# A change to a kernel

A Trainium2 kernel in Tile for eight cores. Each change is traced through the code before it is run; then its result is given, and at the end why.

## The inputs

From the reference program:

~~~python
kernel_name = 'mk_hybrid_d1_jaxref_r4_1f7057'
~~~

The reference program's inputs, by name, type and shape, before any split over the cores:

~~~text
L0_attn_a_x: bfloat16 [16, 512, 256]
L0_attn_a_Wq: bfloat16 [256, 256]
L0_attn_a_bq: bfloat16 [256]
L0_attn_a_Wk: bfloat16 [256, 256]
L0_attn_a_bk: bfloat16 [256]
L0_attn_a_Wv: bfloat16 [256, 256]
L0_attn_a_bv: bfloat16 [256]
L0_attn_a_Wo: bfloat16 [256, 256]
L0_attn_a_bo: bfloat16 [256]
L0_attn_b_Wqkv: bfloat16 [256, 768]
L0_attn_b_Wo: bfloat16 [256, 256]
L0_ffn_g_info: bfloat16 [12, 2, 256]
L0_ffn_W_qkv: bfloat16 [256, 768]
L0_ffn_W_proj: bfloat16 [256, 256]
L0_ffn_b_proj: bfloat16 [256]
~~~

## The kernel

This version passes the check below.

~~~python
import ml_dtypes
import numpy as np
import concourse.bass as bass
import concourse.tile as tile
from concourse import mybir
BF = mybir.dt.bfloat16
F32 = mybir.dt.float32
ALU = mybir.AluOpType
ACTF = mybir.ActivationFunctionType
AX = mybir.AxisListType
NT = 4
H = 16
EPS = 1e-5
VW = 17
def input_shard_spec():
    return {"L0_attn_a_x": (("core_a", "core_b", "hbm"), None, None)}
def _tables():
    p = np.arange(128)
    t = {}
    ident = np.eye(128, dtype=np.float32)
    keep = (p[:, None] <= p[None, :]).astype(np.float32)
    cap = np.where(keep > 0, 3e38, 0.0).astype(np.float32)
    ind = np.zeros((128, 2, 16), np.float32)
    for c in range(2):
        ind[p, c, 8 * c + p // 16] = 1.0
    indp = np.zeros((128, 4, 16), np.float32)
    for j in range(4):
        indp[p, j, 4 * j + p // 32] = (p % 32 < 16).astype(np.float32)
    eo = np.zeros((128, 2), np.float32)
    eo[:, 0] = (p % 32 < 16)
    eo[:, 1] = (p % 32 >= 16)
    inv = 1.0 / 10000.0 ** (np.arange(0, 16, 2, dtype=np.float64) / 16)
    ang = np.arange(512)[None, :] * inv[p % 8][:, None]
    expand = np.zeros((128, 4, 128), np.float32)
    for h in range(16):
        expand[h, h // 4, 32 * (h % 4) + 16] = 1.0
    bfpack = np.concatenate(
        [ident, cap, ind.reshape(128, -1), indp.reshape(128, -1), -0.5 * indp.reshape(128, -1),
         expand.reshape(128, -1)], axis=1
    )
    f32pack = np.concatenate([np.cos(ang), np.sin(ang), ident, eo], axis=1)
    t["bf"] = bfpack.astype(ml_dtypes.bfloat16)
    t["f32"] = f32pack.astype(np.float32)
    return t
class K:
    pass
def kernel(tc: tile.TileContext, ins: dict, outs: list) -> None:
    nc = tc.nc
    with (
        tc.tile_pool(name="cst", bufs=1) as cst,
        tc.tile_pool(name="wk", bufs=2) as wk,
        tc.tile_pool(name="pp", bufs=31) as pp,
    ):
        _emit(tc, ins, outs, cst, wk, pp)
def _emit(tc, ins, outs, cst, wk, pp):
    nc = tc.nc
    E = mybir.EngineType
    k = K()
    tabs = _tables()
    bft_d = nc.inline_tensor(tabs["bf"], name="tab_bf")
    f32t_d = nc.inline_tensor(tabs["f32"], name="tab_f32")
    xsrc = ins["L0_attn_a_x"]
    xin = [cst.tile([128, NT, 256], BF, name=f"xin{b}") for b in range(2)]
    xv = xsrc[0].rearrange("(t p) c -> p t c", p=128)
    bft = cst.tile([128, tabs["bf"].shape[1]], BF, name="bft")
    nc.sync.dma_start(out=xin[0][:, 0:2], in_=xv[:, 0:2])
    nc.scalar.dma_start(out=bft[:], in_=bft_d[:, :])
    nc.sync.dma_start(out=xin[0][:, 2:4], in_=xv[:, 2:4])
    x32 = [cst.tile([128, NT, 256], F32, name=f"x32_{b}") for b in range(2)]
    raw = x32[1][:].rearrange("p t c -> p (t c)").bitcast(BF).rearrange("p (i o c) -> p i o c", i=4, o=2)
    wnames = ["Wq", "Wk", "Wv", "Wo"]
    def loadraw(i, eng):
        eng.dma_start(
            out=raw[:, i], in_=ins["L0_attn_a_" + wnames[i]][:, :].rearrange("(o p) c -> p o c", p=128)
        )
    rows = cst.tile([1, 3, 256], BF, name="rows")
    loadraw(1, nc.scalar)
    loadraw(0, nc.sync)
    for i, n in enumerate(["L0_attn_a_bq", "L0_attn_a_bk"]):
        nc.scalar.dma_start(out=rows[:, i, :], in_=ins[n][:].rearrange("(o c) -> o c", o=1))
    loadraw(2, nc.sync)
    loadraw(3, nc.sync)
    bc = cst.tile([128, 3, 256], BF, name="bc")
    for i, n in enumerate(["L0_attn_a_bv", "L0_attn_a_bo", "L0_ffn_b_proj"]):
        nc.sync.dma_start(out=bc[:, i, :], in_=ins[n][:].rearrange("(o c) -> o c", o=1).to_broadcast([128, 256]))
    nc.sync.dma_start(out=xin[1][:], in_=xsrc[1].rearrange("(t p) c -> p t c", p=128))
    nc.sync.dma_start(out=rows[:, 2, :], in_=ins["L0_ffn_g_info"][0, 0:1, :])
    f32t = cst.tile([128, tabs["f32"].shape[1]], F32, name="f32t")
    def loadw(nm, cols):
        w = cst.tile([128, 2, cols], BF, name="w" + nm)
        nc.sync.dma_start(out=w[:], in_=ins["L0_" + nm][:, :].rearrange("(o p) c -> p o c", p=128))
        return w
    wf = loadw("ffn_W_qkv", 768)
    wfo = loadw("ffn_W_proj", 256)
    nc.sync.dma_start(out=f32t[:], in_=f32t_d[:, :])
    wb = loadw("attn_b_Wqkv", 768)
    wbo = loadw("attn_b_Wo", 256)
    ident = bft[:, 0:128]
    cap = bft[:, 128:256]
    ind = bft[:, 256:288].rearrange("p (c h) -> p c h", c=2)
    indp = bft[:, 288:352].rearrange("p (c h) -> p c h", c=4)
    indl = bft[:, 352:416].rearrange("p (c h) -> p c h", c=4)
    expand = bft[0:16, 416:928].rearrange("p (j m) -> p j m", j=4)
    cosT = f32t[:, 0:512]
    sinT = f32t[:, 512:1024]
    identf = f32t[:, 1024:1152]
    eo = f32t[:, 1152:1154]
    mhalf = cst.tile([128, 16], F32, name="mhalf")
    nc.gpsimd.memset(mhalf[:], -0.5)
    zer = cst.tile([16, 1], F32, name="zer")
    nc.gpsimd.memset(zer[:], 0.0)
    ones = cst.tile([1, 128], BF, name="ones")
    nc.gpsimd.memset(ones[:], 1.0)
    ones2 = cst.tile([2, 128], F32, name="ones2")
    nc.gpsimd.memset(ones2[:], 1.0)
    brow = cst.tile([1, 2, H, 32], BF, name="brow")
    nc.gpsimd.memset(brow[:], 0.0)
    nc.gpsimd.memset(brow[:, 1, :, 16:17], 1.0)
    nc.gpsimd.tensor_copy(brow[:, :, :, 0:16], rows[:, 0:2, :].rearrange("o s (h d) -> o s h d", h=H))
    warm = cst.tile([1, 2], F32, name="warm")
    nc.scalar.activation(warm[:, 0:1], zer[0:1, :], ACTF.Exp)
    wT = {
        n: cst.tile([128, 2, H, 32] if i < 2 else [128, 2, 256], BF, name="T" + n) for i, n in enumerate(wnames)
    }
    for n in ("Wq", "Wk"):
        nc.gpsimd.memset(wT[n][:, :, :, 16:32], 0.0)
    def mm(shape, dt, name):
        return k.pmm.tile(shape, dt, tag="mm", name=name)
    def w_transpose(i):
        n = wnames[i]
        ps = mm([128, 2, 256], BF, "psw")
        for ic in range(2):
            for oc in range(2):
                nc.tensor.transpose(
                    ps[:, ic, oc * 128 : (oc + 1) * 128], raw[:, i, oc, ic * 128 : (ic + 1) * 128], ident
                )
        if i < 2:
            nc.scalar.copy(wT[n][:, :, :, 0:16], ps[:].rearrange("p i (h d) -> p i h d", h=H))
        elif i == 2:
            nc.vector.tensor_copy(wT[n][:], ps[:])
        else:
            nc.vector.tensor_copy(wT[n][:], ps[:])
    xcur = [xin[0], xin[1]]
    rstash = cst.tile([128, 768], F32, name="rstash")
    bqk = cst.tile([128, 2, 4], F32, name="bqk")
    wbr = cst.tile([128, 2, 512], BF, name="wbr")
    gq = cst.tile([128, 2, 16], BF, name="gq")
    roff = [0]
    def WAIT(ns):
        return (None, ns)
    def MM(n, cols):
        return (n * max(27, cols / 2.4 + 2.5), n * cols)
    def layernorm_T(b, s, evac):
        x = xcur[b]
        st = wk.tile([128, NT, 6], F32, tag="st", name="st")
        mv = wk.tile([128, NT, 2], F32, tag="mv", name="mv")
        rs = wk.tile([128, NT, 2], F32, tag="rs", name="rs")
        xn = wk.tile([128, NT, 256], BF, tag="xn", name="xn")
        s.xT = wk.tile([128, 2, 512], BF, tag="xT", name="xT")
        def stats(t0):
            for t in (t0, t0 + 1):
                nc.vector.bn_stats(st[:, t, :], x[:, t, :])
            for t in (t0, t0 + 1):
                nc.vector.bn_aggr(mv[:, t, :], st[:, t, :])
            nc.vector.tensor_scalar_add(rs[:, t0 : t0 + 2, 1], mv[:, t0 : t0 + 2, 1], EPS)
            nc.gpsimd.tensor_tensor(rs[:, t0 : t0 + 2, 0], rs[:, t0 : t0 + 2, 1], mhalf[:, 0:2], op=ALU.pow)
        def norm(t0, eng=nc.vector):
            for t in (t0, t0 + 1):
                eng.tensor_scalar(
                    xn[:, t, :], x[:, t, :], mv[:, t, 0:1], rs[:, t, 0:1], op0=ALU.subtract, op1=ALU.mult
                )
        def rest(t0, done=False):
            if not done:
                norm(t0)
            ps = mm([128, 2, 256], BF, "psx")
            for t in range(2):
                for c in range(2):
                    nc.tensor.transpose(
                        ps[:, c, t * 128 : (t + 1) * 128], xn[:, t0 + t, c * 128 : (c + 1) * 128], ident
                    )
            evac(s.xT[:, :, t0 * 128 : (t0 + 2) * 128], ps[:])
        rest.norm = norm
        return stats, rest
    def proj_T(xT, w, col, name):
        ps = mm([128, 512], F32, name)
        for c in range(2):
            nc.tensor.matmul(ps[:], w[:, c, col : col + 128], xT[:, c, :], start=c == 0, stop=c == 1)
        return ps
    def vproj(s, w, col, dst, bias=None):
        for t0 in (0, 2):
            ps = mm([128, 2, 256], F32, "psv")
            for t in range(2):
                for c in range(2):
                    nc.tensor.matmul(
                        ps[:, t, :], s.xT[:, c, (t0 + t) * 128 : (t0 + t + 1) * 128], w[:, c, col : col + 256],
                        start=c == 0, stop=c == 1,
                    )
            d = dst[:, t0 : t0 + 2, 0:H, 0:16]
            src = ps[:].rearrange("p t (h d) -> p t h d", h=H)
            if bias is None:
                nc.vector.tensor_copy(d, src)
            else:
                for t in range(2):
                    nc.vector.tensor_tensor(
                        d[:, t], src[:, t], bias.rearrange("p (h d) -> p h d", h=H), op=ALU.add
                    )
            yield MM(4, 256)
    def valloc():
        va = wk.tile([128, NT, H + 1, VW], BF, tag="va", name="va")
        nc.gpsimd.memset(va[:, :, 0:H, 16:17], 1.0)
        nc.gpsimd.memset(va[:, :, H, :], 0.0)
        return va
    class Shift:
        def __init__(self):
            self.prod = [pp.tile([128, 3, 512], BF, tag="P", name="prod") for _ in range(4)]
            self.pk = wk.tile([16, 512], F32, tag="pk", name="pk", bufs=1)
            self.u = wk.tile([16, 512], F32, tag="u", name="u", bufs=1)
            self.crow = wk.tile([16, 512], BF, tag="crow", name="crow", bufs=1)
        def norm(self, i):
            ps = mm([16, 512], F32, "psn")
            for j in range(4):
                nc.tensor.matmul(
                    ps[:], (indl if i == 2 else indp)[:, j, :], self.prod[j][:, i, :], start=j == 0, stop=j == 3
                )
            return ps
        def kmax(self):
            ps = self.norm(0)
            nc.vector.tensor_tensor_scan(
                self.pk[:], ps[:], zer[:].to_broadcast([16, 512]), 0.0, op0=ALU.max, op1=ALU.max
            )
        def root(self):
            ps = self.norm(1)
            pk, ui = self.pk, self.u[:].bitcast(mybir.dt.int32)
            nc.vector.tensor_tensor(pk[:], pk[:], ps[:], op=ALU.mult)
            nc.vector.tensor_scalar(ui, pk[:].bitcast(mybir.dt.int32), 1, None, op0=ALU.logical_shift_right)
            nc.vector.tensor_scalar(ui, ui, float(0x1FBD1DF5), None, op0=ALU.add)
        def row(self):
            ps = self.norm(2)
            nc.vector.scalar_tensor_tensor(self.crow[:], self.u[:], -0.4, ps[:], op0=ALU.mult, op1=ALU.add)
    def padded(s):
        s.q = wk.tile([128, 4, 512], BF, tag="q4", name="q4")
        s.k = wk.tile([128, 4, 512], BF, tag="k4", name="k4")
        s.qk = lambda quad, g: (s.k[32 * g : 32 * g + 32, quad, :], s.q[32 * g : 32 * g + 32, quad, :])
        s.hq = lambda quad, g: 4 * quad + g
    def prologue(s, s1):
        stats, rest = layernorm_T(0, s, nc.scalar.copy)
        stats1, rest1 = layernorm_T(1, s1, nc.vector.tensor_copy)
        spin = wk.tile([128, 512], BF, tag="xT", name="spin")
        nc.vector.memset(spin[:], 0.0)
        def warm_pe(n):
            ps = mm([128, 512], F32, "spin")
            for _ in range(n):
                nc.tensor.matmul(ps[:], spin[:, 0:128], spin[:], start=True, stop=True)
        warm_pe(7)
        stats(0)
        stats(2)
        w_transpose(1)
        w_transpose(0)
        warm_pe(4)
        ps = mm([128, 8], F32, "psb")
        for i in range(2):
            for j in range(4):
                nc.tensor.matmul(
                    ps[:, 4 * i + j : 4 * i + j + 1],
                    brow[:, i, 4 * j : 4 * j + 4, :].rearrange("o h d -> o (h d)"), ones[:, 0:1],
                    start=True, stop=True,
                )
        nc.scalar.copy(bqk[:].rearrange("p a j -> p (a j)"), ps[:])
        rest(0)
        rest(2)
        warm_pe(3)
        stats1(0)
        rest1.norm(0, nc.gpsimd)
        stats1(2)
        rest1.norm(2, nc.gpsimd)
        padded(s)
        padded(s1)
        sh = Shift()
        def proj(ps, n, j, s=s):
            w = wT[n][:].rearrange("p i h d -> p i (h d)")
            for c in range(2):
                nc.tensor.matmul(
                    ps, w[:, c, j * 128 : (j + 1) * 128], s.xT[:, c, :], start=c == 0, stop=c == 1
                )
        def second(n, i, dst):
            for j in range(4):
                ps = mm([128, 512], F32, "psk")
                proj(ps[:], n, j, s1)
                nc.scalar.activation(dst[:, j, :], ps[:], ACTF.Identity, bias=bqk[:, i, j : j + 1])
        for j in range(4):
            ps = mm([128, 512], F32, "psk")
            proj(ps[:], "Wk", j)
            nc.scalar.activation(s.k[:, j, :], ps[:], ACTF.Identity, bias=bqk[:, 1, j : j + 1])
            nc.vector.tensor_tensor(sh.prod[j][:, 0], s.k[:, j], s.k[:, j], op=ALU.mult)
        qps = [k.pmm.tile([128, 512], F32, tag="q", name="psq") for _ in range(4)]
        for j in range(4):
            proj(qps[j][:], "Wq", j)
        rest1(0, True)
        rest1(2, True)
        sh.kmax()
        for j in range(4):
            bcol = bqk[:, 0, j : j + 1]
            if j == 3:
                nc.vector.tensor_scalar_add(s.q[:, j, :], qps[j][:], bcol)
            else:
                nc.scalar.activation(s.q[:, j, :], qps[j][:], ACTF.Identity, bias=bcol)
            for i in (2, 3) if j == 3 else (j - 1,) if j else ():
                nc.vector.tensor_tensor(sh.prod[i][:, 1], s.q[:, i], s.q[:, i], op=ALU.mult)
                e = nc.vector if i == 3 else nc.gpsimd
                e.tensor_tensor(sh.prod[i][:, 2], s.q[:, i], s.k[:, i], op=ALU.mult)
        second("Wk", 1, s1.k)
        sh.root()
        second("Wq", 0, s1.q)
        sh.row()
        for j in range(4):
            nc.tensor.matmul(qps[j][:], expand[:, j, :], sh.crow[:], start=False, stop=True, skip_group_check=True)
        for j in range(4):
            bcol = bqk[:, 0, j : j + 1]
            if j % 2:
                nc.vector.tensor_scalar_add(s.q[:, j, :], qps[j][:], bcol)
            else:
                nc.scalar.activation(s.q[:, j, :], qps[j][:], ACTF.Identity, bias=bcol)
    def crit_a(s):
        sh = Shift()
        for i, a, c, eng in ((0, s.k, s.k, nc.gpsimd), (2, s.q, s.k, nc.gpsimd)):
            for j in range(4):
                eng.tensor_tensor(sh.prod[j][:, i], a[:, j], c[:, j], op=ALU.mult)
        yield WAIT(3500)
        for j in range(4):
            nc.vector.tensor_tensor(sh.prod[j][:, 1], s.q[:, j], s.q[:, j], op=ALU.mult)
        yield WAIT(1500)
        sh.kmax()
        yield MM(4, 512)
        yield WAIT(1200)
        sh.root()
        yield MM(4, 512)
        yield WAIT(2000)
        sh.row()
        yield MM(4, 512)
        for j in range(4):
            (nc.scalar if j % 2 else nc.sync).dma_start(
                out=s.q[16:128:32, j, :], in_=sh.crow[4 * j : 4 * j + 4, :]
            )
    def w_vo():
        w_transpose(2)
        yield MM(4, 128)
        w_transpose(3)
        yield MM(4, 128)
    def add_bias(b, x, row):
        for t in range(NT):
            nc.gpsimd.tensor_tensor(x32[b][:, t], x[b][:, t], bc[:, row, :], op=ALU.add)
            yield WAIT(600)
    def rest_a(b, s):
        s.v = valloc()
        yield from vproj(s, wT["Wv"], 0, s.v, bc[:, 0, :])
        yield from add_bias(b, xin, 1)
        s.xb = x32[b]
    def eo_quads(s):
        s.qk = lambda quad, g: (
            s.k[32 * g : 32 * g + 32, quad // 2, :],
            s.qe[32 * g : 32 * g + 32, quad % 2, quad // 2, :],
        )
        s.hq = lambda quad, g: 8 * (quad // 2) + 2 * g + quad % 2
    def split_eo(s, hf):
        for e in range(2):
            nc.vector.tensor_scalar_mul(
                s.qe[:, e, :, hf * 256 : hf * 256 + 256], s.qp[:, :, hf * 256 : hf * 256 + 256], eo[:, e : e + 1]
            )
    def half_proj(s, w, col, hf):
        ps = mm([128, 2, 256], F32, "psqk")
        for c in range(2):
            for i in range(2):
                nc.tensor.matmul(
                    ps[:, c, :], w[:, i, col + c * 128 : col + c * 128 + 128],
                    s.xT[:, i, hf * 256 : hf * 256 + 256], start=i == 0, stop=i == 1,
                )
        return ps
    def qk_alloc(s):
        s.k = wk.tile([128, 2, 512], BF, tag="k4", name="k2")
        s.qp = wk.tile([128, 2, 512], BF, tag="q2", name="q2")
        s.qe = wk.tile([128, 2, 2, 512], BF, tag="q4", name="qeo")
    def qk_f(s, hf):
        if hf == 0:
            qk_alloc(s)
        for o, d in ((256, s.k), (0, s.qp)):
            ps = half_proj(s, wf, o, hf)
            nc.vector.tensor_copy(d[:, :, hf * 256 : hf * 256 + 256], ps[:])
            yield MM(4, 256)
        split_eo(s, hf)
        if hf:
            eo_quads(s)
    def sim_f(b, s):
        sq = wk.tile([128, 2, 512], BF, tag="xn", name="sq")
        nc.vector.tensor_tensor(sq[:], s.qp[:], s.qp[:], op=ALU.mult)
        yield WAIT(1000)
        ps = mm([128, 2, NT, 16], F32, "pss")
        for t in range(NT):
            for i, (a, m) in enumerate(((sq, ind), (s.qp, gq))):
                for c in range(2):
                    nc.tensor.matmul(
                        ps[:, i, t, :], a[:, c, t * 128 : (t + 1) * 128], m[:, c, :], start=c == 0, stop=c == 1
                    )
        yield MM(32, 16)
        nd = wk.tile([128, 2, 64], F32, tag="nd", name="nd")
        nc.vector.tensor_copy(nd[:], ps[:].rearrange("p i t h -> p i (t h)"))
        n2 = nd[:, 0]
        y = wk.tile([128, 64], F32, tag="ny", name="ny")
        tt = wk.tile([128, 64], F32, tag="nt", name="nt")
        yi = y[:].bitcast(mybir.dt.int32)
        nc.vector.tensor_scalar(yi, n2.bitcast(mybir.dt.int32), 1, None, op0=ALU.logical_shift_right)
        nc.vector.tensor_scalar(yi, yi, -1.0, float(0x5F3759DF), op0=ALU.mult, op1=ALU.add)
        for _ in range(3):
            nc.vector.scalar_tensor_tensor(tt[:], y[:], -0.5, y[:], op0=ALU.mult, op1=ALU.mult)
            nc.vector.tensor_tensor(tt[:], tt[:], n2, op=ALU.mult)
            nc.vector.scalar_tensor_tensor(y[:], tt[:], 1.5, y[:], op0=ALU.add, op1=ALU.mult)
        nc.vector.tensor_tensor(y[:], y[:], nd[:, 1], op=ALU.mult)
        nc.vector.reduce_sum(
            k.sim[:, 0, b * NT : (b + 1) * NT], y[:].rearrange("p (t h) -> p t h", t=NT), axis=AX.X
        )
    def rest_f(b, s):
        if b == 0:
            yield from sim_f(b, s)
        s.vr = valloc()
        yield from vproj(s, wf, 512, s.vr)
        yield from add_bias(b, x32, 2)
        s.xb = x32[b]
    def qk_b(s, hf):
        if hf == 0:
            qk_alloc(s)
        h = slice(hf * 256, hf * 256 + 256)
        for o, d in ((256, s.k), (0, s.qp)):
            ts = []
            for w, tab in ((wb, cosT), (wbr, sinT)):
                ts.append(wk.tile([128, 2, 256], BF, tag="t%d" % len(ts), name="trot"))
                ps = half_proj(s, w, o, hf)
                nc.vector.tensor_tensor(
                    ts[-1][:], ps[:], tab[:, h].unsqueeze(1).to_broadcast([128, 2, 256]), op=ALU.mult
                )
                yield MM(4, 256)
            nc.vector.tensor_tensor(d[:, :, h], ts[0][:], ts[1][:], op=ALU.add)
        split_eo(s, hf)
        if hf:
            eo_quads(s)
    def rest_b(b, s):
        s.v = valloc()
        yield from vproj(s, wb, 512, s.v)
        s.xb = x32[b]
    def exchange():
        sim = k.sim
        nc.vector.tensor_scalar_mul(sim[:, 1, :], sim[:, 0, :], -1.0)
        for t in (0, NT):
            nc.vector.memset(sim[0:5, :, t : t + 1], -1e30)
        loc = wk.tile([128, 2], F32, tag="loc", name="loc")
        nc.vector.reduce_max(loc[:], sim[:], axis=AX.X)
        every = wk.tile([128, 8, 2], F32, tag="evs", name="evs")
        with tc.collective(replica_groups=[list(range(8))], shared_outs=[every[:]], sems=1) as cc:
            inc = cc.remote_dma_broadcast_einops(every[:], loc[:], remote_sem=cc.sems[0], repeat="R p f -> S p R f")
            cc.wait_inc(cc.sems[0], inc, acquire=[every[:]])
        k.every = every
    def masks():
        sim = k.sim
        m1 = wk.tile([128, 2], F32, tag="m1", name="m1")
        nc.vector.reduce_max(m1[:], k.every[:].rearrange("p r f -> p f r"), axis=AX.X)
        ps = mm([128, 128], F32, "psm")
        nc.tensor.transpose(ps[0:2, :], m1[:], identf)
        m2 = wk.tile([2, 3], F32, tag="m2", name="m2")
        nc.vector.reduce_max(m2[:, 2:3], ps[0:2, :], axis=AX.X)
        nc.vector.tensor_scalar_mul(m2[:, 0:2], identf[0:2, 0:2], m2[:, 2:3])
        yield WAIT(800)
        ps2 = mm([128, 2], F32, "psm2")
        nc.tensor.matmul(ps2[:], ones2[:], m2[:, 0:2], start=True, stop=True)
        t3 = wk.tile([128, 3], F32, tag="mm3", name="mm3")
        nc.vector.tensor_scalar(t3[:, 0:1], ps2[:, 1:2], -0.1, None, op0=ALU.mult)
        nc.vector.scalar_tensor_tensor(t3[:, 1:2], ps2[:, 0:1], 0.9, t3[:, 0:1], op0=ALU.mult, op1=ALU.add)
        k.mk = wk.tile([128, 2, 2 * NT], F32, tag="mk", name="mk")
        k.wq = wk.tile([128, 2 * NT, 2], F32, tag="wq", name="wq")
        nc.vector.tensor_scalar(k.mk[:, 0, :], sim[:, 0, :], t3[:, 1:2], None, op0=ALU.is_gt)
        nc.vector.tensor_scalar(k.mk[:, 1, :], k.mk[:, 0, :], -1.0, 1.0, op0=ALU.mult, op1=ALU.add)
        nc.vector.tensor_copy(k.wq[:], k.mk[:].rearrange("p s t -> p t s"))
        for t in (0, NT):
            nc.vector.memset(k.mk[0:5, :, t : t + 1], 1.0)
            nc.vector.memset(k.wq[0:5, t : t + 1, :], 0.5)
        yield WAIT(800)
    def v_masked(b, s):
        s.vm = wk.tile([128, NT, H, 2, VW], BF, tag="vm", name="vm")
        for t in range(NT):
            for g in range(2):
                eng = nc.vector if t < 1 else nc.gpsimd
                eng.tensor_scalar(
                    s.vm[:, t, :, g, :], s.vr[:, t, 0:H], k.mk[:, g, b * NT + t : b * NT + t + 1], 1.0,
                    op0=ALU.mult, op1=ALU.mult,
                )
    def units(s):
        quads = range(4)
        for t in range(NT):
            if not s.causal or t == 3:
                for quad in quads:
                    for g in range(4):
                        yield t, g, [(quad, kb) for kb in range(NT)]
            elif t == 0:
                for g in range(4):
                    yield t, g, [(quad, 0) for quad in quads]
            elif t == 1:
                for q0 in (0, 2):
                    for g in range(4):
                        yield t, g, [(q0 + i // 2, i % 2) for i in range(4)]
            else:
                for i in range(3):
                    for g in range(4):
                        yield t, g, [(i, 0), (i, 1), (i, 2), (3, i)]
    def score_tiles(s):
        s.loc = {}
        late = []
        us = list(units(s))
        for i in range(0, len(us), 3):
            grp = us[i : i + 3]
            n = len(grp)
            sc = k.psc.tile([128, 3, 512], F32, tag="sc", name="sc")
            for _ in range(k.spin):
                nc.tensor.matmul(sc[:, 0, :], ident, wf[:, 0, 0:512], start=True, stop=True)
            P = pp.tile([128, 3, 512], BF, tag="P", name="P")
            for j in range(4):
                for m, (t, g, segs) in enumerate(grp):
                    quad, kb = segs[j]
                    kk, qq = s.qk(quad, g)
                    nc.tensor.matmul(
                        sc[:, m, j * 128 : (j + 1) * 128], kk[:, kb * 128 : (kb + 1) * 128],
                        qq[:, t * 128 : (t + 1) * 128], start=True, stop=True,
                    )
                    s.loc[s.hq(quad, g), kb, t] = (P, m, j * 128)
            nc.scalar.activation(P[:, 0:n], sc[:, 0:n], ACTF.Exp, scale=0.25)
            if s.causal:
                todo = clamp(P, grp, s.ceng)
                if len(late) == 2:
                    run(late.pop(0))
                late.append(todo)
            yield
        for f in late:
            run(f)
    def clamp(P, grp, eng):
        n = len(grp)
        P4 = P[:].rearrange("p m (j c) -> p m j c", c=128)
        diag = [[j for j in range(4) if segs[j][1] == t] for t, g, segs in grp]
        if all(d == diag[0] for d in diag):
            todo = [(0, n, diag[0])]
        else:
            todo = [(m, m + 1, d) for m, d in enumerate(diag)]
        for m0, m1, d in todo:
            st = d[1] - d[0] if len(d) > 1 else 1
            v = P4[:, m0:m1, d[0] : d[-1] + 1 : st, :]
            cp = cap.unsqueeze(1).unsqueeze(1).to_broadcast([128, m1 - m0, len(d), 128])
            if eng is nc.vector:
                eng.tensor_tensor(v, v, cp, op=ALU.min)
            else:
                eng.affine_select(
                    v, v, [[0, m1 - m0], [0, len(d)], [1, 128]], ALU.is_ge, 0.0, base=0, channel_multiplier=-1
                )
            yield
    def stash(n):
        o = roff[0]
        roff[0] += n
        return rstash[:, o : o + n]
    def av_mms(s, t, h, o, rhs):
        nkb = t + 1 if s.causal else NT
        for kb in range(nkb):
            P, n, c0 = s.loc[h, kb, t]
            nc.tensor.matmul(o, P[:, n, c0 : c0 + 128], rhs(kb), start=kb == 0, stop=kb == nkb - 1)
    def post(b, s, wo, qk=None):
        oT = wk.tile([128, 2, 512], BF, tag="oT", name="oT")
        Os = {}
        def av_plain(t):
            av = mm([128, H, 32], F32, "av")
            for h in range(H):
                av_mms(
                    s, t, h, av[:, h, :],
                    lambda kb: s.v[:, kb].rearrange("p h d -> p (h d)")[:, h * VW : h * VW + 32],
                )
                yield MM(t + 1 if s.causal else NT, 32)
            rc = stash(16)
            nc.vector.reciprocal(rc, av[:, :, 16])
            O = wk.tile([128, H, 16], BF, tag="O1", name="O1")
            nc.vector.tensor_tensor(O[:], av[:, :, 0:16], rc.unsqueeze(2).to_broadcast([128, H, 16]), op=ALU.mult)
            Os[t] = O
        def av_mask(t):
            O = wk.tile([128, 2, H, 16], BF, tag="O2", name="O2")
            for hf in range(2):
                av = mm([128, 8, 64], F32, "av")
                for i in range(8):
                    h = 8 * hf + i
                    av_mms(
                        s, t, h, av[:, i, 0 : 2 * VW],
                        lambda kb: s.vm[:, kb, h, :, :].rearrange("p g d -> p (g d)"),
                    )
                    yield MM(NT, 34)
                a4 = av[:, :, 0 : 2 * VW].rearrange("p h (g d) -> p h g d", g=2)
                rc = stash(16).rearrange("p (h g) -> p h g", g=2)
                nc.vector.reciprocal(rc, a4[:, :, :, 16])
                rw = wk.tile([128, 8, 2], F32, tag="rw", name="rw")
                nc.vector.tensor_tensor(
                    rw[:], rc, k.wq[:, b * NT + t, :].unsqueeze(1).to_broadcast([128, 8, 2]), op=ALU.mult
                )
                nc.vector.tensor_tensor(
                    O[:, :, 8 * hf : 8 * hf + 8, :].rearrange("p g h d -> p h g d"), a4[:, :, :, 0:16],
                    rw[:].unsqueeze(3).to_broadcast([128, 8, 2, 16]), op=ALU.mult,
                )
            Os[t] = O
        def trans(t):
            O = Os[t]
            if s.masked:
                ps = mm([128, 2, 128], F32, "pso")
                for c in range(2):
                    for g in range(2):
                        nc.tensor.matmul(
                            ps[:, c, :], O[:, g, 8 * c : 8 * c + 8, :].rearrange("p h d -> p (h d)"), ident,
                            start=g == 0, stop=g == 1,
                        )
            else:
                ps = mm([128, 2, 128], BF, "pso")
                for c in range(2):
                    nc.tensor.transpose(
                        ps[:, c, :], O[:, 8 * c : 8 * c + 8, :].rearrange("p h d -> p (h d)"), ident
                    )
            nc.vector.tensor_copy(oT[:, :, t * 128 : (t + 1) * 128], ps[:])
            yield MM(4 if s.masked else 2, 128)
        def proj(t0, nt=1):
            ps = mm([128, 2, 256], F32, "psp")
            for i in range(nt):
                for c in range(2):
                    nc.tensor.matmul(
                        ps[:, i, :], oT[:, c, (t0 + i) * 128 : (t0 + i + 1) * 128], wo[:, c, :],
                        start=c == 0, stop=c == 1,
                    )
            dst = xin[b] if s.final else x32[b]
            nc.vector.tensor_tensor(dst[:, t0 : t0 + nt, :], s.xb[:, t0 : t0 + nt, :], ps[:, 0:nt], op=ALU.add)
            yield MM(nt * 2, 256)
        def mix(g, ins):
            for i, c in enumerate(g):
                yield c
                yield from ins.get(i, ())
        def then(g, f, *a):
            yield from g
            f(*a)
        av = av_mask if s.masked else av_plain
        if s.final:
            for t in range(NT):
                while b == 1 and k.cur < (16 * t + 18) // 3 + 2:
                    yield WAIT(1331)
                ins = {5: trans(t - 1), 13: then(proj(t - 1), gather, b, t - 1)} if t else {}
                yield from mix(av(t), ins)
            yield WAIT(1000)
            yield from trans(3)
            yield WAIT(500)
            yield from then(proj(3), gather, b, 3)
            return
        nxt = s.nxt
        xcur[b] = x32[b]
        stats, rest = layernorm_T(b, nxt, nc.vector.tensor_copy)
        def rest_(t0):
            rest(t0)
            yield MM(4, 128)
        yield from av(0)
        if s.masked:
            yield from av(1)
            yield from mix(av(2), {3: trans(0), 8: trans(1), 13: then(proj(0, 2), stats, 0)})
            yield from mix(av(3), {4: trans(2), 12: rest_(0)})
        else:
            yield from mix(av(1), {3: trans(0), 11: proj(0)})
            yield from mix(av(2), {3: trans(1), 11: then(proj(1), stats, 0)})
            yield from mix(av(3), {3: trans(2), 8: rest_(0), 13: proj(2)})
        q0 = qk(nxt, 0)
        yield next(q0)
        yield next(q0)
        yield from trans(3)
        yield WAIT(500)
        yield from proj(2, 2) if s.masked else proj(3)
        stats(2)
        yield from q0
        yield WAIT(2400)
        yield from rest_(2)
        yield WAIT(600)
        yield from qk(nxt, 1)
    def gather(b, t):
        every = wk.tile([128, 8, 256], BF, tag="every", name="every")
        with tc.collective(replica_groups=[list(range(8))], shared_outs=[every[:]], sems=1) as cc:
            inc = cc.remote_dma_broadcast_einops(
                every[:], xin[b][:, t, :], remote_sem=cc.sems[0], repeat="R p f -> S p R f"
            )
            cc.wait_inc(cc.sems[0], inc, acquire=[every[:]])
        for r0, eng in ((0, nc.sync), (4, nc.scalar if b else nc.sync)):
            eng.dma_start(
                out=outs[0].rearrange("(r b) s c -> s b r c", b=2)[t * 128 : (t + 1) * 128, b, r0 : r0 + 4],
                in_=every[:, r0 : r0 + 4],
            )
    def late_setup():
        gsq = cst.tile([1, 256], F32, name="gsq")
        gn = cst.tile([1, 16], F32, name="gn")
        gn2 = cst.tile([1, 16], F32, name="gn2")
        grow = cst.tile([1, 256], BF, name="grow")
        nc.vector.tensor_tensor(gsq[:], rows[:, 2, :], rows[:, 2, :], op=ALU.mult)
        nc.vector.reduce_sum(gn[:], gsq[:].rearrange("o (h d) -> o h d", h=H), axis=AX.X)
        nc.gpsimd.tensor_tensor(gn2[:], gn[:], mhalf[0:1, 0:16], op=ALU.pow)
        nc.vector.tensor_tensor(
            grow[:].rearrange("o (h d) -> o h d", h=H), rows[:, 2, :].rearrange("o (h d) -> o h d", h=H),
            gn2[:].unsqueeze(2).to_broadcast([1, H, 16]), op=ALU.mult,
        )
        yield WAIT(5500)
        ps = mm([128, 2], F32, "psg")
        for c in range(2):
            nc.tensor.matmul(ps[:, c : c + 1], grow[:, c * 128 : (c + 1) * 128], ones[:, 0:1], start=True, stop=True)
        gcol = cst.tile([128, 2], F32, name="gcol")
        nc.vector.tensor_copy(gcol[:], ps[:])
        for c in range(2):
            nc.vector.tensor_scalar_mul(gq[:, c, :], ind[:, c, :], gcol[:, c : c + 1])
        wv = wb[:, :, 0:512].rearrange("p i (h u d) -> p i h u d", u=2, d=8)
        wrv = wbr[:].rearrange("p i (h u d) -> p i h u d", u=2, d=8)
        for i in range(2):
            nc.gpsimd.tensor_scalar(wrv[:, i, :, 0, :], wv[:, i, :, 1, :], -1.0, 1.0, op0=ALU.mult, op1=ALU.mult)
            nc.gpsimd.tensor_copy(wrv[:, i, :, 1, :], wv[:, i, :, 0, :])
        yield MM(2, 32)
    def mk(causal=False, masked=False, final=False):
        s = K()
        s.causal, s.masked, s.final = causal, masked, final
        return s
    def run(g):
        for _ in g:
            pass
    SLOT = 1331
    BUDGET = 650
    BUSY = 860
    class Stream:
        def __init__(self, gens):
            self.g = (c for g in gens for c in g)
            self.ready = 0
            self.done = False
        def step(self, now):
            while not self.done and now >= self.ready:
                c = next(self.g, None)
                if c is None:
                    self.done = True
                elif c[0] is None:
                    self.ready = now + c[1]
                else:
                    return c
            return None
    def window(s, main, fill=()):
        fill = Stream(fill)
        def drain():
            yield from fill.g
        main = Stream([drain() if g is DRAIN else g for g in main])
        k.cur = 0
        k.spin = 0
        for _ in score_tiles(s):
            now = k.cur * SLOT
            k.cur += 1
            spent = cols = 0
            while spent < BUDGET:
                c = main.step(now + spent) or fill.step(now + spent)
                if c is None:
                    break
                spent += c[0]
                cols += c[1]
            k.spin = 0
        k.cur = 99
        run(fill.g)
        run(main.g)
    DRAIN = object()
    def simx(b, s):
        yield from sim_f(b, s)
        exchange()
    L1 = [mk(causal=True) for _ in range(2)]
    L2 = [mk(masked=True) for _ in range(2)]
    L3 = [mk() for _ in range(2)]
    L4 = [mk(masked=True, final=True) for b in range(2)]
    for b in range(2):
        L1[b].nxt, L2[b].nxt, L3[b].nxt = L2[b], L3[b], L4[b]
    def newsim():
        k.sim = wk.tile([128, 2, 2 * NT], F32, tag="sim", name="sim")
    def domask(b, s):
        if b == 0:
            yield from masks()
        v_masked(b, s)
    def windows():
        window(L1[0], [crit_a(L1[1])], [w_vo(), rest_a(0, L1[0])])
        newsim()
        window(L1[1], [post(0, L1[0], wT["Wo"], qk_f)], [rest_a(1, L1[1]), late_setup()])
        window(L2[0], [post(1, L1[1], wT["Wo"], qk_f), DRAIN, simx(1, L2[1])], [rest_f(0, L2[0])])
        window(L2[1], [rest_f(1, L2[1]), domask(0, L2[0]), post(0, L2[0], wfo, qk_b)])
        window(L3[0], [domask(1, L2[1]), post(1, L2[1], wfo, qk_b)], [rest_b(0, L3[0])])
        newsim()
        window(L3[1], [post(0, L3[0], wbo, qk_f)], [rest_b(1, L3[1])])
        window(L4[0], [post(1, L3[1], wbo, qk_f), DRAIN, simx(1, L4[1])], [rest_f(0, L4[0])])
        window(
            L4[1],
            [rest_f(1, L4[1]), domask(0, L4[0]), post(0, L4[0], wfo), domask(1, L4[1]), post(1, L4[1], wfo)],
        )
    with tc.manual_schedule(engines={E.PE, E.Activation, E.DVE, E.Pool}):
        L1[0].ceng, L1[1].ceng = nc.vector, nc.gpsimd
        with tc.tile_pool(name="ppr", bufs=4, space=bass.MemoryType.PSUM) as k.pmm:
            prologue(L1[0], L1[1])
        with (
            tc.tile_pool(name="psc", bufs=2, space=bass.MemoryType.PSUM) as k.psc,
            tc.tile_pool(name="pmm", bufs=2, space=bass.MemoryType.PSUM) as k.pmm,
        ):
            windows()
~~~

## The check

Each version is built for the chip and then run in the instruction-level simulator with its race detector on. The run must end, and the outputs must be finite and agree with the reference within bounds. A version can fail by a data race, a semaphore race, a deadlock, NaN or inf, wrong values, a read of memory that it has not written, or a refusal by the build. The simulator fills memory that was never written with NaN and refuses most reads of bytes that still belong to an earlier tile. Tile gives a tile its slot at its first write; tiles of one tag take their slots in the order in which the code first writes them, while other ready work may be reordered; a deadlock over slots is found when the kernel is built.

## Change 1, to the kernel above

~~~diff
--- before.py
+++ after.py
@@ -409,11 +409,21 @@
         yi = y[:].bitcast(mybir.dt.int32)
         nc.vector.tensor_scalar(yi, n2.bitcast(mybir.dt.int32), 1, None, op0=ALU.logical_shift_right)
         nc.vector.tensor_scalar(yi, yi, -1.0, float(0x5F3759DF), op0=ALU.mult, op1=ALU.add)
-        for _ in range(3):
-            nc.vector.scalar_tensor_tensor(tt[:], y[:], -0.5, y[:], op0=ALU.mult, op1=ALU.mult)
-            nc.vector.tensor_tensor(tt[:], tt[:], n2, op=ALU.mult)
-            nc.vector.scalar_tensor_tensor(y[:], tt[:], 1.5, y[:], op0=ALU.add, op1=ALU.mult)
-        nc.vector.tensor_tensor(y[:], y[:], nd[:, 1], op=ALU.mult)
+        for _ in range(2):
+            if b:
+                nc.vector.scalar_tensor_tensor(tt[:], y[:], -0.5, y[:], op0=ALU.mult, op1=ALU.mult)
+                nc.vector.tensor_tensor(tt[:], tt[:], n2, op=ALU.mult)
+                nc.vector.scalar_tensor_tensor(y[:], tt[:], 1.5, y[:], op0=ALU.add, op1=ALU.mult)
+            else:
+                nc.gpsimd.tensor_tensor(tt[:], y[:], y[:], op=ALU.mult)
+                nc.gpsimd.tensor_tensor(tt[:], tt[:], n2, op=ALU.mult)
+                nc.gpsimd.tensor_scalar(tt[:], tt[:], -0.5, 1.5, op0=ALU.mult, op1=ALU.add)
+                nc.gpsimd.tensor_tensor(y[:], tt[:], y[:], op=ALU.mult)
+        if b:
+            nc.vector.tensor_tensor(y[:], y[:], nd[:, 1], op=ALU.mult)
+        else:
+            nc.gpsimd.tensor_tensor(y[:], y[:], nd[:, 1], op=ALU.mult)
+            yield WAIT(4000)
         nc.vector.reduce_sum(
             k.sim[:, 0, b * NT : (b + 1) * NT], y[:].rearrange("p (t h) -> p t h", t=NT), axis=AX.X
         )
@@ -452,26 +462,34 @@
             nc.vector.memset(sim[0:5, :, t : t + 1], -1e30)
         loc = wk.tile([128, 2], F32, tag="loc", name="loc")
         nc.vector.reduce_max(loc[:], sim[:], axis=AX.X)
+        yield WAIT(300)
+        ps = mm([128, 128], F32, "psm")
+        nc.tensor.transpose(ps[0:2, :], loc[:], identf)
+        yield MM(1, 256)
+        m2 = wk.tile([2, 3], F32, tag="m2", name="m2")
+        nc.vector.reduce_max(m2[:, 2:3], ps[0:2, :], axis=AX.X)
+        nc.vector.tensor_scalar_mul(m2[:, 0:2], identf[0:2, 0:2], m2[:, 2:3])
+        yield WAIT(600)
+        ps2 = mm([128, 2], F32, "psm2")
+        nc.tensor.matmul(ps2[:], ones2[:], m2[:, 0:2], start=True, stop=True)
+        yield MM(1, 16)
+        all2 = wk.tile([128, 2], F32, tag="all2", name="all2")
+        nc.vector.tensor_copy(all2[:], ps2[:])
         every = wk.tile([128, 8, 2], F32, tag="evs", name="evs")
         with tc.collective(replica_groups=[list(range(8))], shared_outs=[every[:]], sems=1) as cc:
-            inc = cc.remote_dma_broadcast_einops(every[:], loc[:], remote_sem=cc.sems[0], repeat="R p f -> S p R f")
+            inc = cc.remote_dma_broadcast_einops(
+                every[:], all2[:], remote_sem=cc.sems[0], repeat="R p f -> S p R f"
+            )
             cc.wait_inc(cc.sems[0], inc, acquire=[every[:]])
         k.every = every
+        yield WAIT(4000)
     def masks():
         sim = k.sim
         m1 = wk.tile([128, 2], F32, tag="m1", name="m1")
         nc.vector.reduce_max(m1[:], k.every[:].rearrange("p r f -> p f r"), axis=AX.X)
-        ps = mm([128, 128], F32, "psm")
-        nc.tensor.transpose(ps[0:2, :], m1[:], identf)
-        m2 = wk.tile([2, 3], F32, tag="m2", name="m2")
-        nc.vector.reduce_max(m2[:, 2:3], ps[0:2, :], axis=AX.X)
-        nc.vector.tensor_scalar_mul(m2[:, 0:2], identf[0:2, 0:2], m2[:, 2:3])
-        yield WAIT(800)
-        ps2 = mm([128, 2], F32, "psm2")
-        nc.tensor.matmul(ps2[:], ones2[:], m2[:, 0:2], start=True, stop=True)
         t3 = wk.tile([128, 3], F32, tag="mm3", name="mm3")
-        nc.vector.tensor_scalar(t3[:, 0:1], ps2[:, 1:2], -0.1, None, op0=ALU.mult)
-        nc.vector.scalar_tensor_tensor(t3[:, 1:2], ps2[:, 0:1], 0.9, t3[:, 0:1], op0=ALU.mult, op1=ALU.add)
+        nc.vector.tensor_scalar(t3[:, 0:1], m1[:, 1:2], -0.1, None, op0=ALU.mult)
+        nc.vector.scalar_tensor_tensor(t3[:, 1:2], m1[:, 0:1], 0.9, t3[:, 0:1], op0=ALU.mult, op1=ALU.add)
         k.mk = wk.tile([128, 2, 2 * NT], F32, tag="mk", name="mk")
         k.wq = wk.tile([128, 2 * NT, 2], F32, tag="wq", name="wq")
         nc.vector.tensor_scalar(k.mk[:, 0, :], sim[:, 0, :], t3[:, 1:2], None, op0=ALU.is_gt)
@@ -480,16 +498,17 @@
         for t in (0, NT):
             nc.vector.memset(k.mk[0:5, :, t : t + 1], 1.0)
             nc.vector.memset(k.wq[0:5, t : t + 1, :], 0.5)
-        yield WAIT(800)
-    def v_masked(b, s):
+    def v_masked(b, s, ndve):
         s.vm = wk.tile([128, NT, H, 2, VW], BF, tag="vm", name="vm")
-        for t in range(NT):
-            for g in range(2):
-                eng = nc.vector if t < 1 else nc.gpsimd
-                eng.tensor_scalar(
-                    s.vm[:, t, :, g, :], s.vr[:, t, 0:H], k.mk[:, g, b * NT + t : b * NT + t + 1], 1.0,
-                    op0=ALU.mult, op1=ALU.mult,
-                )
+        for i in range(2 * NT):
+            t, g = i // 2, i % 2
+            eng = nc.vector if i < ndve else nc.gpsimd
+            eng.tensor_scalar(
+                s.vm[:, t, :, g, :], s.vr[:, t, 0:H], k.mk[:, g, b * NT + t : b * NT + t + 1], 1.0,
+                op0=ALU.mult, op1=ALU.mult,
+            )
+            if i >= ndve:
+                yield WAIT(0 if ndve else 450)
     def units(s):
         quads = range(4)
         for t in range(NT):
@@ -516,8 +535,6 @@
             grp = us[i : i + 3]
             n = len(grp)
             sc = k.psc.tile([128, 3, 512], F32, tag="sc", name="sc")
-            for _ in range(k.spin):
-                nc.tensor.matmul(sc[:, 0, :], ident, wf[:, 0, 0:512], start=True, stop=True)
             P = pp.tile([128, 3, 512], BF, tag="P", name="P")
             for j in range(4):
                 for m, (t, g, segs) in enumerate(grp):
@@ -633,6 +650,10 @@
             dst = xin[b] if s.final else x32[b]
             nc.vector.tensor_tensor(dst[:, t0 : t0 + nt, :], s.xb[:, t0 : t0 + nt, :], ps[:, 0:nt], op=ALU.add)
             yield MM(nt * 2, 256)
+        def gate(t):
+            n = (4, 12, 24, 40)[t] if s.causal else 16 * (t + 1)
+            while s.cur < (n + 2) // 3 + 2:
+                yield WAIT(1)
         def mix(g, ins):
             for i, c in enumerate(g):
                 yield c
@@ -643,8 +664,7 @@
         av = av_mask if s.masked else av_plain
         if s.final:
             for t in range(NT):
-                while b == 1 and k.cur < (16 * t + 18) // 3 + 2:
-                    yield WAIT(1331)
+                yield from gate(t)
                 ins = {5: trans(t - 1), 13: then(proj(t - 1), gather, b, t - 1)} if t else {}
                 yield from mix(av(t), ins)
             yield WAIT(1000)
@@ -658,24 +678,29 @@
         def rest_(t0):
             rest(t0)
             yield MM(4, 128)
+        yield from gate(0)
         yield from av(0)
         if s.masked:
+            yield from gate(1)
             yield from av(1)
+            yield from gate(2)
             yield from mix(av(2), {3: trans(0), 8: trans(1), 13: then(proj(0, 2), stats, 0)})
+            yield from gate(3)
             yield from mix(av(3), {4: trans(2), 12: rest_(0)})
         else:
+            yield from gate(1)
             yield from mix(av(1), {3: trans(0), 11: proj(0)})
+            yield from gate(2)
             yield from mix(av(2), {3: trans(1), 11: then(proj(1), stats, 0)})
+            yield from gate(3)
             yield from mix(av(3), {3: trans(2), 8: rest_(0), 13: proj(2)})
-        q0 = qk(nxt, 0)
-        yield next(q0)
-        yield next(q0)
+        yield WAIT(900)
         yield from trans(3)
-        yield WAIT(500)
+        yield WAIT(450)
         yield from proj(2, 2) if s.masked else proj(3)
         stats(2)
-        yield from q0
-        yield WAIT(2400)
+        yield from qk(nxt, 0)
+        yield WAIT(1000)
         yield from rest_(2)
         yield WAIT(600)
         yield from qk(nxt, 1)
@@ -726,7 +751,6 @@
             pass
     SLOT = 1331
     BUDGET = 650
-    BUSY = 860
     class Stream:
         def __init__(self, gens):
             self.g = (c for g in gens for c in g)
@@ -742,31 +766,32 @@
                 else:
                     return c
             return None
-    def window(s, main, fill=()):
+    def window(s, main, fill=(), carry=()):
         fill = Stream(fill)
+        carry = Stream(carry)
         def drain():
-            yield from fill.g
+            for c in fill.g:
+                if c[0] is not None:
+                    yield c
+            fill.done = True
         main = Stream([drain() if g is DRAIN else g for g in main])
-        k.cur = 0
-        k.spin = 0
+        s.cur = 0
         for _ in score_tiles(s):
-            now = k.cur * SLOT
-            k.cur += 1
-            spent = cols = 0
+            now = s.cur * SLOT
+            s.cur += 1
+            spent = 0
             while spent < BUDGET:
-                c = main.step(now + spent) or fill.step(now + spent)
+                c = main.step(now + spent) or fill.step(now + spent) or carry.step(now + spent)
                 if c is None:
                     break
                 spent += c[0]
-                cols += c[1]
-            k.spin = 0
-        k.cur = 99
+        s.cur = 99
         run(fill.g)
         run(main.g)
     DRAIN = object()
     def simx(b, s):
         yield from sim_f(b, s)
-        exchange()
+        yield from exchange()
     L1 = [mk(causal=True) for _ in range(2)]
     L2 = [mk(masked=True) for _ in range(2)]
     L3 = [mk() for _ in range(2)]
@@ -775,24 +800,24 @@
         L1[b].nxt, L2[b].nxt, L3[b].nxt = L2[b], L3[b], L4[b]
     def newsim():
         k.sim = wk.tile([128, 2, 2 * NT], F32, tag="sim", name="sim")
-    def domask(b, s):
-        if b == 0:
-            yield from masks()
-        v_masked(b, s)
+    def domask(L):
+        masks()
+        yield from v_masked(0, L[0], 6)
     def windows():
-        window(L1[0], [crit_a(L1[1])], [w_vo(), rest_a(0, L1[0])])
+        p = [post(b, L1[b], wT["Wo"], qk_f) for b in range(2)]
+        window(L1[0], [crit_a(L1[1])], [w_vo(), rest_a(0, L1[0])], p[0:1])
         newsim()
-        window(L1[1], [post(0, L1[0], wT["Wo"], qk_f)], [rest_a(1, L1[1]), late_setup()])
-        window(L2[0], [post(1, L1[1], wT["Wo"], qk_f), DRAIN, simx(1, L2[1])], [rest_f(0, L2[0])])
-        window(L2[1], [rest_f(1, L2[1]), domask(0, L2[0]), post(0, L2[0], wfo, qk_b)])
-        window(L3[0], [domask(1, L2[1]), post(1, L2[1], wfo, qk_b)], [rest_b(0, L3[0])])
+        window(L1[1], p[0:1], [rest_a(1, L1[1]), late_setup()], p[1:2])
+        window(L2[0], [p[1], DRAIN, simx(1, L2[1])], [rest_f(0, L2[0])])
+        p = [post(b, L2[b], wfo, qk_b) for b in range(2)]
+        window(L2[1], [domask(L2), p[0]], [rest_f(1, L2[1])], [v_masked(1, L2[1], 0), p[1]])
+        p3 = [post(b, L3[b], wbo, qk_f) for b in range(2)]
+        window(L3[0], [p[1]], [rest_b(0, L3[0])], p3[0:1])
         newsim()
-        window(L3[1], [post(0, L3[0], wbo, qk_f)], [rest_b(1, L3[1])])
-        window(L4[0], [post(1, L3[1], wbo, qk_f), DRAIN, simx(1, L4[1])], [rest_f(0, L4[0])])
-        window(
-            L4[1],
-            [rest_f(1, L4[1]), domask(0, L4[0]), post(0, L4[0], wfo), domask(1, L4[1]), post(1, L4[1], wfo)],
-        )
+        window(L3[1], p3[0:1], [rest_b(1, L3[1])], p3[1:2])
+        window(L4[0], [p3[1], DRAIN, simx(1, L4[1])], [rest_f(0, L4[0])])
+        p = [post(b, L4[b], wfo) for b in range(2)]
+        window(L4[1], [domask(L4), p[0], v_masked(1, L4[1], 0), p[1]], [rest_f(1, L4[1])])
     with tc.manual_schedule(engines={E.PE, E.Activation, E.DVE, E.Pool}):
         L1[0].ceng, L1[1].ceng = nc.vector, nc.gpsimd
         with tc.tile_pool(name="ppr", bufs=4, space=bass.MemoryType.PSUM) as k.pmm:
~~~

### Trace

Step 1. The diff in order:
- `sim_f`: two Newton rounds instead of three. For `b == 0` they run on gpsimd over the SBUF tiles `tt`, `y`, `nd`, then `WAIT(4000)` before `reduce_sum`.
- `exchange`: becomes a generator. The cross-partition maximum (`psm`, `m2`, `psm2`, tag "mm") moves before the broadcast, and a new tile `all2` is sent.
- `masks`: no PE work now; `t3` is built from `m1`. It is no longer a generator.
- `v_masked(b, s, ndve)`: becomes a generator with one `WAIT` after each gpsimd instruction.
- `score_tiles`: the spin loop is removed.
- `post`: `gate(t)` is added, and waits and the `qk` order are altered.
- `window`: a third stream, `carry`, and `s.cur` in place of `k.cur`; `drain` drops waits.
- `windows`: `post` generators are held in lists, and most of them are passed first as carry, then as main.

Step 2. `sim_f` on gpsimd. The operands `y`, `tt`, `nd[:, 0]`, `nd[:, 1]` are all SBUF; `nd` was copied out of PSUM by the vector engine. The Trainium skill's GPSIMD reference bars PSUM operands, and none is one. The algebra is `y * (1.5 - 0.5*y*y*n2)`, the same as before. Two rounds from the 0x5F3759DF seed leave a relative error near 5e-6, small for a threshold comparison.

Step 3. `exchange`. Is everything written before it is read? `loc` is written by `reduce_max`, transposed into `ps[0:2, :]`, and reduced to `m2[:, 2:3]`. `m2[:, 0:2]` is `identf[0:2, 0:2]` scaled by it. `ones2` [2,128] against [2,2] gives [128,2], all of which is copied to `all2`. The broadcast fills `every` [128,8,2], and `m1` takes the maximum over r on every partition. This is the same global maximum. `simx` uses `yield from exchange()`, so the body does run, and `run(main.g)` completes it before `masks()` in the next window.

Step 4. `gate` against the delayed clamps. In the causal case the clamp of tile i-2 runs while tile i is processed. After tile i, `s.cur` is i+1. For t=0, n=4 needs tiles 0 and 1, and the gate asks for cur >= 4, so i=3 and clamps 0 and 1 are done. For t=2, n=24 needs tiles 0..7, and the gate asks for 10, so i=9 and clamp 7 is done. For t=3 the gate is 16 with 14 tiles, so `av(3)` falls into the next window at cur=99. Non-causal, t=3 asks for 24 with 22 tiles, with the same effect. Gates hold.

Step 5. Do the `post` generators survive being dropped by a Stream? `self.g = (c for g in gens for c in g)` iterates with a plain `for`, and `p` keeps a reference, so discarding the expression does not close them. `p[0]` resumes as main in the next window.

Step 6. Window `L1[0]`, carry `p[0]`: it needs `s.v` and later `s.xb`. Slot 0 issues `w_vo` (223+223) and the first `vproj` (437). Slot 1 issues the second, and only then does fill return None. `av(0)` starts at slot 3 with cur=4. `s.xb` is set when fill is stepped at slot 6, before `proj(0)` at chunk 11 of `av(1)`. The order holds.

Step 7. What else sits in a carry list? In window `L2[1]` it is `[v_masked(1, L2[1], 0), p[1]]`. `p[1]` is resumed by `window(L3[0], [p[1]], ...)`. The `v_masked` generator is built inline and held by nobody else. After the tile loop, `window` does only `run(fill.g)` and `run(main.g)`; there is no run of `carry.g`. Does `v_masked` finish inside the 22 slots (64 units / 3)?

Step 8. How fast can it go? With ndve=0 every one of the 8 instructions is followed by `yield WAIT(450)`. `step` then sets `ready = now + 450` and returns None, and the slot loop breaks. So one instruction is issued per slot, and only in slots where main and fill both return None.

Step 9. Main of this window, with BUDGET 650. `domask` costs nothing (`WAIT(0)`). `av_mask` chunks are MM(4,34)=108; `trans` and `rest_` are 223; `proj(0,2)` and each `qk_b` chunk are 437.
- Slots 0..3: 7 chunks each, 28 in all. Slot 4: the last 4 of `av(1)` and 3 of `av(2)`.
- Slots 5, 6, 7: the rest of `av(2)` through chunk 13, both `trans`, and `proj(0,2)`.
- Slots 8, 9, 10: `av(2)` 14 and 15, `av(3)` 0..12, `trans(2)`, `rest_(0)`.
- Slot 11: `av(3)` 13..15 (324), then WAIT(900). Fill issues its first `vproj`, 761.
- Slot 12 (now 15972): `trans(3)` 223, WAIT(450); fill's second `vproj`, 660. Stop.
- Slot 13: `proj(2,2)` and one `qk_b` chunk, 873. Slot 14: two chunks, 873.
- Slot 15: the last chunk, then WAIT(1000). Fill bias t0, WAIT(600). Carry: instruction 0.
- Slot 16 (21296, main ready at 21402): fill t1; carry: instruction 1.
- Slot 17: `rest_(2)` 223, WAIT(600); fill t2; carry: instruction 2.
- Slots 18 and 19: four `qk_b` chunks, 873 each.
- Slot 20: main ends; fill t3; carry: instruction 3.
- Slot 21: fill ends; carry: instruction 4.
The loop ends there.

Step 10. So five of eight were issued: i=0..4, that is t=0 and t=1 with both g, and t=2 with g=0. Never issued: (t=2, g=1), (t=3, g=0), (t=3, g=1). Slot 12 passes the budget by only 10; even with that slot granted, the count is six, still short.

Step 11. Does anything else write those bytes? `s.vm` is assigned only in `v_masked`, and `window(L3[0], [p[1]], [rest_b(0, L3[0])], p3[0:1])` has no mask step. `p[1]` is at `gate(0)` or earlier and then runs `av_mask(0)`, whose `rhs(kb)` is `s.vm[:, kb, h, :, :]` for kb 0..3. At kb=2 the g=1 half is unwritten, and at kb=3 both halves are. Tag "vm" has bufs=2 and `L2[1].vm` is its second tile, so its slot never held an earlier one either. The matmul reads never-written SBUF.

Step 12. Remaining places. `window(L4[1], ...)` puts `v_masked(1, L4[1], 0)` in main, which is run to its end; its `vr` comes from the fill, which is stepped whenever main waits and is run before main at the end. `rstash` use is unchanged: 128+256+128+256=768. Tags "oT" and "mv" keep at most two live tiles, since at most one `post` in main and one in carry are under way at a time.

Step 13. Weighing: the lost tail of `v_masked` follows from the emission-time arithmetic and so holds on every schedule. The forecast is a read of unwritten parts of `L2[1].vm`, whose NaN would be the consequence rather than the cause.

Verdict before the run: it reads memory that it has not written, or goes out of bounds (chance of passing: 5 in 100).

### Result

The version read memory that it had not written, or went out of bounds.

~~~text
concourse.bass_interp.WorkerFailure: Worker process crashed during simulation: 1 (exit code 1), 2 (exit code 1), 3 (exit code 1), 4 (exit code 1), 5 (exit code 1), 6 (exit code 1), 7 (exit code 1), 8 (exit code 1)
Worker 1 raised RuntimeError: Attempt to read data for sbuf tensor vm_2600 (id: 205) accessed memory that's partially uninitialized
(The other workers' errors are in this exception's `raised`, and on stderr.)
~~~

## Trying a fix

Steps 7 to 11 found this fault. The message reports a partly uninitialized SBUF tensor, `vm_2600`, which fits `L2[1].vm` after five of eight writes. This repair keeps the inline `v_masked(1, L2[1], 0)` referenced and finishes it before `p[1]` reads; main of `L3[0]` does both, keeping its pacing.

~~~diff
--- before.py
+++ after.py
@@ -811,7 +811,8 @@
         window(L2[0], [p[1], DRAIN, simx(1, L2[1])], [rest_f(0, L2[0])])
         p = [post(b, L2[b], wfo, qk_b) for b in range(2)]
-        window(L2[1], [domask(L2), p[0]], [rest_f(1, L2[1])], [v_masked(1, L2[1], 0), p[1]])
+        vm = v_masked(1, L2[1], 0)
+        window(L2[1], [domask(L2), p[0]], [rest_f(1, L2[1])], [vm, p[1]])
         p3 = [post(b, L3[b], wbo, qk_f) for b in range(2)]
-        window(L3[0], [p[1]], [rest_b(0, L3[0])], p3[0:1])
+        window(L3[0], [vm, p[1]], [rest_b(0, L3[0])], p3[0:1])
         newsim()
         window(L3[1], p3[0:1], [rest_b(1, L3[1])], p3[1:2])
~~~

The generator resumes at its sixth instruction, so all eight writes precede `av_mask(0)`. The three resumed waits move `p[1]` to slot 3. The 31 slots of tag "P" hold 22 old tiles and 9 new ones, so tile 9 needs the reads of `av(0)`, issued by slot 5; later tiles also have room. No "mm" tile of main stays open across a main wait. What remains is mainly a fault hidden in the later layers. Chance of passing: 88 in 100.

The patched version passed the check.

The run confirms that the remaining writes (three by the count of steps 9 and 10), issued in main of window `L3[0]` before `p[1]`, close the fault. The patch cures it and keeps the carry turns, but `p[1]` starts three slots later there. The run does not test the slot arithmetic of the forecast by itself, and the patched version was not run on a chip. Running the held `vm` to its end after window `L2[1]` would also serve.

## Why change 1 failed

The deciding rule comes from the code of `window`: it runs `fill.g` and `main.g` to their ends but never `carry.g`, so a carry generator that nothing else holds loses its remaining instructions. Before the change, `domask(1, L2[1])` stood in main ahead of `post`, and its mask loop had no waits.

A chip would be harmed too (not run): the matmuls would take leftover SBUF bytes as masked V, and no instruction supplies the right ones.

The trace in hindsight. The forecast was right. Step 7 decided it by finding no run of `carry.g`, and steps 9 and 10 turned it into a count, which recounts the same. The clamp gates of step 4 and the 768 columns of step 12 also hold. The failing run settles that the tail is not completed elsewhere. The patched version's pass shows that the two Newton rounds of step 2 stay within the check's bounds on these inputs; it does not measure their error.

To carry over. When generators that emit instructions are interleaved and may be left unfinished at the end of a window, check for each one that something still holds it and runs it to the end before the consumer of its tile is emitted. Count the turns a low-priority stream really gets.
